# A change to a kernel

A Trainium2 kernel in raw Bass. Each change is traced through the code before it is run; then its result is given, and at the end why.

## The inputs

From the reference program:

~~~python
kernel_name = 'mk_macaron_d2_jaxref_r8_bc59e0'
~~~

The reference program's inputs, by name, type and shape:

~~~text
L0_attn_x: float32 [8, 256, 128]
L0_attn_w_in: float32 [8, 16, 16]
L0_attn_b_in: float32 [8, 16]
L0_attn_w_a: float32 [8, 16, 16]
L0_attn_b_a: float32 [8, 16]
L0_attn_a_param: float32 [128]
L0_ffn_Wr: float32 [8, 128]
L0_ffn_W1: float32 [8, 512, 128]
L0_ffn_b1: float32 [8, 512]
L0_ffn_W2: float32 [8, 128, 512]
L0_ffn_b2: float32 [8, 128]
L1_attn_Wqkv: float32 [128, 384]
L1_attn_bqkv: float32 [384]
L1_attn_Wproj: float32 [128, 128]
L1_attn_bproj: float32 [128]
L1_attn_w1: float32 [1, 32]
L1_attn_b1: float32 [32]
L1_attn_w2: float32 [32, 16]
L1_attn_b2: float32 [16]
L1_attn_c_param: float32 []
L1_attn_L_multiplier: float32 []
L1_ffn_Wqkv: float32 [6, 128, 3072]
L1_ffn_q_scale: float32 [6, 64]
L1_ffn_k_scale: float32 [6, 64]
L1_ffn_Wo: float32 [6, 1024, 128]
L1_ffn_ln_g: float32 [6, 128]
L1_ffn_ln_b: float32 [6, 128]
L1_ffn_W1: float32 [6, 128, 682]
L1_ffn_b1: float32 [6, 682]
L1_ffn_W2: float32 [6, 341, 128]
L1_ffn_b2: float32 [6, 128]
~~~

## The kernel

This version passes the check below. Parts that the changes do not touch are left out, as marked.

~~~python
import numpy as np
import concourse.bass as bass
from concourse import mybir
from contextlib import ExitStack
FP32 = mybir.dt.float32
BF16 = mybir.dt.bfloat16
FP32R = mybir.dt.float32r
ALU = mybir.AluOpType
ACT = mybir.ActivationFunctionType
AX = mybir.AxisListType
P = 128
B, T = 8, 256
# ... lines 13 to 16 left out
BIG = 1.0e30
# ... lines 18 to 21 left out
NH, HD, BW = 16, 8, 32
HV = HD + 2
INIT_L = 512.0
DEPTH, HEADS, DH, WIN = 6, 16, 64, 32
INNER = HEADS * DH
DI = int(P * 4 * 2 / 3)
HG = 4
# ... lines 29 to 40 left out
def layer_norm_block(nc, res, src, dst, add_shifted=None):
    bank, avg, eps = res["bank"], res["avg"], res["eps"]
    with ExitStack() as ctx:
# ... lines 44 to 56 left out
        with nc.Block() as block:
            @block.tensor
            def _(pe):
                for c in range(NC):
                    if add_shifted is not None:
# ... lines 62 to 69 left out
            def _(dve):
                if add_shifted is not None:
# ... lines 72 to 120 left out
def moe_phase(nc, res, d, M, XN):
    bank, ident = res["bank"], res["ident"]
    with ExitStack() as ctx:
# ... lines 124 to 151 left out
        up, act_d, down, weighed, added = sem("moe_up"), sem("moe_act"), sem("moe_down"), sem("moe_weighed"), sem("moe_added")
# ... lines 153 to 156 left out
        with nc.Block() as block:
# ... lines 158 to 176 left out
            def _(act):
                act.wait_ge(dch, 2)
                nc.scalar.activation(pr[:, :, :], lg[:, :, :], ACT.Exp).then_inc(lgd, 1)
                for q in range(TILES // 4):
                    act.wait_ge(combT_d, q + 1)
                    nc.scalar.activation(combT[:, q * CH:(q + 1) * CH], bank[1 + q][0:EXPERTS, :],
                                         ACT.Copy).then_inc(combT_e, 1)
            @block.vector
            def _(dve):
# ... lines 186 to 190 left out
                L = bank[0][:, 0:TE].rearrange("p (t e) -> p t e", e=EXPERTS)
# ... lines 192 to 220 left out
        with nc.Block() as block:
# ... lines 222 to 236 left out
            def _(pe):
# ... lines 238 to 245 left out
                def out(e, par, c, first):
# ... lines 247 to 252 left out
                    i.then_inc(down, 1)
# ... lines 254 to 267 left out
            def _(act):
                def gelus(e, par, c, first):
                    if not (first and c < 2 and par == 0):
                        act.wait_ge(down, idx(e, c) - 1)
                    if c == 0:
                        act.wait_ge(w_ld[par], (e - par) * 24 + 48)
                    for f in range(FB):
                        act.wait_ge(up, idx(e, c) * FB + (f + 1))
                        nc.scalar.activation(H[:, c % 2, f * CH:(f + 1) * CH], bank[f][:, :], ACT.Gelu,
                                             bias=bb[:, par, f:f + 1]).then_inc(act_d, 1)
                def pair(k, first):
                    for par in range(2):
                        for c in range(NC):
                            gelus(k * 2 + par, par, c, first)
# ... lines 282 to 285 left out
            def _(dve):
                def weigh(k, par, c, first):
                    e = k * 2 + par
                    if c == 0:
                        dve.wait_ge(cb_ld[par], k * 16 + 16)
                        dve.wait_ge(w_ld[par], k * 48 + 48)
                    dve.wait_ge(down, idx(e, c) + 1)
                    if not (first and par == 0 and c < 2):
                        dve.wait_ge(added, idx(e, c) - 1)
                    nc.vector.scalar_tensor_tensor(out=tmp[:, c % 2, :], in0=bank[4 + c % 2][:, :],
                                                   scalar=bb[:, par, FB:FB + 1], in1=cbc[:, par, c * CH:(c + 1) * CH],
                                                   op0=ALU.add, op1=ALU.mult).then_inc(weighed, 1)
                for par in range(2):
                    for c in range(NC):
                        weigh(0, par, c, True)
                with dve.Fori(1, EXPERTS // 2) as k:
                    for par in range(2):
                        for c in range(NC):
                            weigh(k, par, c, False)
# ... lines 305 to 321 left out
    bank = res["bank"]
# ... lines 323 to 430 left out
def local_transformer_phase(nc, res, d, X):
    bank, avg, eps, ident = res["bank"], res["avg"], res["eps"], res["ident"]
    A, TB, V_, PT_, F_, W_ = bank[0:2], bank[2], bank[2], bank[5], bank[6], bank[7]
# ... lines 434 to 437 left out
    with ExitStack() as ctx:
# ... lines 439 to 463 left out
        vv = sb("lt_vv", [P, 2, 2, HG * DH])
# ... lines 465 to 477 left out
        qkp, sqd, rotd, padd, ssd, qkd, tT, tE = [[sem(f"lt_{n}{t}") for t in range(2)] for n in (
            "qkp", "sqd", "rotd", "padd", "ssd", "qkd", "tT", "tE")]
        vmd, lnd, y0d, newt, rnd = [sem("lt_" + n) for n in ("vmd", "lnd", "y0d", "newt", "rnd")]
        simd, mskd, mxd, expd, rdd, pnd = [sem("lt_" + n) for n in ("simd", "mskd", "mxd", "expd", "rdd", "pnd")]
        ptT, ptE, pvd, oTe, wod, xup = [sem("lt_" + n) for n in ("ptT", "ptE", "pvd", "oTe", "wod", "xup")]
        vp, vE, vst, xcd, xsd = [sem("lt_" + n) for n in ("vp", "vE", "vst", "xcd", "xsd")]
# ... lines 484 to 486 left out
        fg, fgd, fa, fhd, fy, fx = [sem("lt_f" + n) for n in ("g", "gd", "a", "hd", "y", "x")]
# ... lines 488 to 499 left out
        def high_group(act, layer, j):
            act.wait_ge(wrld[j], layer * 16 + 16)
            nc.scalar.activation(wh[:, j * GROUPCOLS:(j + 1) * GROUPCOLS], wraw[:, j, :], ACT.Copy).then_inc(whigh, 1)
# ... lines 503 to 506 left out
        def high_up(act, layer):
# ... lines 508 to 510 left out
            nc.scalar.activation(w1h[:, :], w1[:, :], ACT.Copy).then_inc(w1high, 1)
# ... lines 512 to 514 left out
        with nc.Block() as block:
            @block.sync
            def _(sp):
# ... lines 518 to 522 left out
                sp.dma_start(d["v_scratch"][:, 0:WIN, :].rearrange("n p c -> p n c"),
                             vv[0:WIN, :, :, :].rearrange("p n t c -> p (n t) c")).then_inc(ist, 16)
# ... lines 525 to 548 left out
            def _(pool):
                nc.gpsimd.memset(vv[0:WIN, :, :, :], 0.0).then_inc(ipad, 1)
# ... lines 551 to 554 left out
        def unit(layer, s):
            while s < 0:
                layer, s = layer - 1, s + UL
            while s >= UL:
                layer, s = layer + 1, s - UL
            if isinstance(layer, int) and not 0 <= layer < DEPTH:
                return None
            return layer, s
        def back(u, k):
            return unit(u[0], u[1] - k)
        def ahead(u, k):
            return unit(u[0], u[1] + k) or (DEPTH - 1, UL - 1)
        def pair(layer, p):
            u = unit(layer, p * UP)
            return u and (u[0], u[1] // UP)
        def chunk(layer, s, after):
            return None if (s - after) % UP else pair(layer, (s - after) // UP)
        def next_layer(layer, s, after, j):
            u = unit(layer, s - after - j)
            return None if u is None or u[1] or (isinstance(layer, int) and layer == DEPTH) else u[0] + 1
        def upto(eng, s, u, n=1, per=1):
            if u is not None:
                eng.wait_ge(s, u[0] * (UL * per) + (u[1] * per + n))
        def upto_pair(eng, s, c, n=1, per=1):
            if c is not None:
                eng.wait_ge(s, c[0] * (NP * per) + (c[1] * per + n))
        def level(eng, u):
            if u is None or isinstance(u[0], int):
# ... lines 583 to 587 left out
        def stream(eng, slot, tail):
            for s in range(UL):
                slot(0, s)
            for layer in range(1, DEPTH):
                for s in range(UL):
                    slot(layer, s)
            for s in range(tail):
                slot(DEPTH, s)
# ... lines 596 to 601 left out
        with nc.Block() as block:
            @block.sync
            def _(sp):
                def spread(u):
                    k = u[1] % 4
                    upto(sp, vE, u)
                    rows = d["v_scratch"][k, WIN:WIN + T, :]
                    sp.dma_start(rows.rearrange("(t p) c -> p t c", t=2), vv[:, u[1] % 2, :, :]).then_inc(vst, 16)
                    upto(sp, vst, u, 16, 16)
                    for r in range(2):
                        windows = bass.AP(tensor=rows.tensor, offset=k * (WIN + T) * HG * DH + r * 2 * DH,
                                          ap=[[HG * DH, 2 * WIN], [WIN * HG * DH, 8], [1, 2 * DH]])
                        sp.dma_start(vw[64 * r:64 * r + 64, k, :, :], windows).then_inc(vld[k], 16)
                def reload(layer, s):
                    later = running(layer)
                    if s == 17:
                        for j in range(GJ):
                            sp.wait_ge(wlow, layer * GJ + (j + 1))
                            load_group(sp, layer + 1, j)
                    if later and 2 <= s < 2 + GJ:
                        upto(sp, wod, unit(layer, s - 2 - GJ))
                        load_output_group(sp, layer, s - 2)
                    if later and s == 6:
                        sp.wait_ge(w1low, layer)
                        load_columns(sp, w1, "lt_w1", layer, 0, w1ld)
                    if later and s == 8:
                        sp.wait_ge(fn2, layer * NP)
                        load_columns(sp, fva, "lt_fv", layer, 0, fvald)
# ... lines 630 to 636 stand in the diff
                        sp.wait_ge(fx, layer * (4 * NP))
                        load_columns(sp, fvo, "lt_fv", layer, 2, fvold)
# ... lines 639 to 650 stand in the diff
            def _(pe):
                def project(u, t):
                    j, half = u[1] % GJ, batch(u) % 2
                    x = xh[:, half, t, :], xl[:, half, t, :]
                    if j == 0:
                        pe.wait_ge(xsd, u[0] * B + (batch(u) + 1))
                    if u[1] < GJ:
                        pe.wait_ge(wlow, u[0] * GJ + (j + 1))
                    upto(pe, sqd[t], back(u, 1))
                    upto(pe, rotd[t], back(u, 1), 2, 2)
                    c = slice(j * GROUPCOLS, j * GROUPCOLS + 512)
                    exact_product(nc, A[t][:, :], x, (wh[:, c], wl[:, c])).then_inc(qkp[t], 1)
# ... lines 663 to 677 stand in the diff
                                            (xh[:, half, t, :], xl[:, half, t, :]), (wh[:, c], wl[:, c]))
                    ins.then_inc(vp, 1)
                def scores(u):
                    par = u[1] % 2
                    here, read, taken = level(pe, u), level(pe, back(u, 1)), level(pe, back(u, 3))
                    pe.wait_ge(xsd, 1)
                    pe.wait_ge(tE[0], here)
                    pe.wait_ge(tE[1], here)
                    if read is not None:
                        pe.wait_ge(mskd, read)
                    if taken is not None:
                        pe.wait_ge(oTe, taken)
# ... lines 690 to 699 left out
                def turn_weights(u):
                    pe.wait_ge(vld[u[1] % 4], u[0] * (UL * 8) + (u[1] // 4 * 32 + 32))
                    if u[1] % UP == 5:
                        upto_pair(pe, fgd, pair(u[0], (u[1] - 13) // UP), 2, 3)
                    upto(pe, pnd, u)
                    upto(pe, ptE, back(u, 1))
# ... lines 706 to 709 left out
                def weigh(u):
                    k = u[1] % 4
                    read, taken, turned = level(pe, ahead(u, 2)), level(pe, back(u, 1)), level(pe, u)
                    pe.wait_ge(xsd, 1)
                    pe.wait_ge(ptE, turned)
                    if taken is not None:
                        pe.wait_ge(oTe, taken)
                    if read is not None:
# ... lines 718 to 727 left out
                    ins.then_inc(pvd, 1)
                def merge(u):
# ... lines 730 to 733 left out
                    if j == 0 and unit(u[0], u[1] - 1):
# ... lines 735 to 739 left out
                def mean(c):
                    upto_pair(pe, fhd, pair(c[0], c[1] - 1), 2, 3)
                    pe.wait_ge(xup, c[0] * (2 * B) + (4 * c[1] + 4))
                    nc.tensor.matmul(two(F_[:, :]), avg[:, :], xs(c), start=True, stop=True).then_inc(fmean, 1)
                def variance(c):
                    upto_pair(pe, fhd, pair(c[0], c[1] - 1), 3, 3)
                    upto_pair(pe, fsq, c)
                    nc.tensor.matmul(F_[:, :], avg[:, :], sqf[:, :], start=True, stop=True).then_inc(fvar, 1)
                def gate(c, k):
                    o, n = DB[k]
                    upto_pair(pe, flo, c)
                    if k == 0:
                        upto_pair(pe, fx, pair(c[0], c[1] - 1), 4, 4)
                    elif k == 1:
                        upto(pe, ptE, unit(c[0], UP * c[1] + 12))
                    else:
                        upto_pair(pe, fgd, c, 1, 3)
# ... lines 757 to 759 left out
                    exact_product(nc, into[0:n, :], (w1h[:, DI + o:DI + o + n], w1l[:, DI + o:DI + o + n]),
                                  (rh[:, :], rl[:, :])).then_inc(fg, 1)
                def linear(c, k):
                    o, n = DB[k]
                    if k == 0:
                        upto_pair(pe, fgd, c, 3, 3)
                    elif k == 1:
                        upto_pair(pe, fhd, c, 1, 3)
                    else:
                        upto_pair(pe, fdev, pair(c[0], c[1] + 1), 1, 1)
                        if pair(c[0], c[1] + 1) is None:
                            upto_pair(pe, fhd, c, 2, 3)
                    exact_product(nc, F_[0:n, :], (w1h[:, o:o + n], w1l[:, o:o + n]), (rh[:, :], rl[:, :])).then_inc(fa, 1)
                def down(c):
                    upto_pair(pe, flog, pair(c[0], c[1] + 1), 1, 1)
                    if c[1] == 0:
                        pe.wait_ge(w2ld, c[0] * 16 + 16)
                    upto_pair(pe, fhd, c, 3, 3)
                    for k, (o, n) in enumerate(DB):
                        ins = nc.tensor.matmul(F_[:, :], w2[0:n, k * P:(k + 1) * P], hh[0:n, k, :], start=(k == 0), stop=(k == 2))
# ... lines 780 to 828 stand in the diff
                def square_of(u, t):
                    upto(act, qkp[t], u)
                    upto(act, ssd[t], back(u, 1))
                    nc.scalar.activation(sq[:, t, :], A[t][:, :], ACT.Square).then_inc(sqd[t], 1)
                def take_turned(u, t):
                    upto(act, tT[t], u)
                    upto(act, simd, back(u, 2))
                    nc.scalar.activation(qkT[:, u[1] % 2, :, WIN + t * P:WIN + (t + 1) * P],
                                         TB.rearrange("p (a n) -> p a n", a=4), ACT.Copy).then_inc(tE[t], 1)
                def first_guess(u):
                    par = u[1] % 2
                    upto(act, vmd, u)
                    nc.scalar.activation(y0[:, par, :], vm[:, par, :], ACT.Ln, scale=2.0 ** 20).then_inc(lnd, 1)
                    upto(act, lnd, u)
                    upto(act, rnd, back(u, 2))
                    nc.scalar.activation(y0[:, par, :], y0[:, par, :], ACT.Exp, scale=-0.5,
                                         bias=res["ln1024"][:, 0:1]).then_inc(y0d, 1)
                def exponentials(u, e):
                    par = u[1] % 2
                    upto(act, mxd, u)
                    upto(act, rdd, back(u, 2))
                    for c in range(4 * e, 4 * e + 4):
                        p = pb[:, u[1] % 4, c, :]
                        ins = nc.scalar.activation(p, p, ACT.Exp, bias=mx[:, par, c:c + 1], accum_out=sm[:, par, c:c + 1])
                    ins.then_inc(expd, 1)
                def take_weights(u):
                    upto(act, ptT, u)
# ... lines 856 to 861 stand in the diff
                    nc.scalar.activation(oT[:, u[1] % 2, :, :], O2, ACT.Copy).then_inc(oTe, 1)
                def square_deviation(c):
                    upto_pair(act, fdev, c)
                    nc.scalar.activation(sqf[:, :], dev[:, :], ACT.Square).then_inc(fsq, 1)
                def inverse_deviation(c):
                    upto_pair(act, fvar, c)
                    nc.scalar.activation(sqf[:, :], F_[:, :], ACT.Ln, bias=eps[:, 0:1]).then_inc(flog, 1)
                    upto_pair(act, flog, c)
                    upto_pair(act, flo, pair(c[0], c[1] - 1))
                    nc.scalar.activation(rs[:, :], sqf[:, :], ACT.Exp, scale=-0.5).then_inc(frs, 1)
                def high(c):
                    upto_pair(act, fn2, c)
                    upto_pair(act, fa, pair(c[0], c[1] - 1), 3, 3)
                    nc.scalar.activation(rh[:, :], rs[:, :], ACT.Copy).then_inc(fhi, 1)
                def gelus(c):
# ... lines 877 to 883 stand in the diff
                    nc.scalar.preload_act_table_set("natural_log_exp_and_others")
                def slot(L, s):
                    u0, u1, u2, u3, u5 = unit(L, s), unit(L, s - 1), unit(L, s - 2), unit(L, s - 3), unit(L, s - 5)
                    if s == 15 and running(L):
# ... lines 888 to 921 stand in the diff
                        high_group(act, next_layer(L, s, 30, 1), 1)
                    if next_layer(L, s, 30, 2) is not None:
                        high_group(act, next_layer(L, s, 30, 2), 2)
                    if next_layer(L, s, 30, 3) is not None:
                        high_group(act, next_layer(L, s, 30, 3), 3)
                nc.scalar.preload_act_table_set("natural_log_exp_and_others")
                stream(act, slot, 10)
            @block.vector
            def _(dve):
                def table(u, t, cs):
                    o = (2 * t + cs) * 2 * DH
# ... lines 933 to 935 left out
                def sine(u, t):
                    upto(dve, sqd[t], u)
                    upto(dve, padd[t], back(u, 1))
                    a4 = A[t][:, :].rearrange("p (w h u c) -> p w h u c", w=2, u=2, c=DH // 2)
                    o4 = t2[:, t, :].rearrange("p (w h u c) -> p w h u c", w=2, u=2, c=DH // 2)
                    s4 = table(u, t, 1).rearrange("p (w u c) -> p w u c", w=2, u=2).unsqueeze(2).to_broadcast([P, 2, HG, 2, DH // 2])
                    nc.vector.tensor_tensor(o4, a4[:, :, :, ::-1, :], s4, ALU.mult).then_inc(rotd[t], 1)
                def cosine(u, t):
                    upto(dve, sqd[t], u)
                    upto(dve, tT[t], back(u, 2))
                    c3 = table(u, t, 0).rearrange("p (w c) -> p w c", w=2).unsqueeze(2).to_broadcast([P, 2, HG, DH])
                    nc.vector.tensor_tensor(t1[:, u[1] % 2, t, :].rearrange("p (w h c) -> p w h c", w=2, c=DH),
                                            A[t][:, :].rearrange("p (w h c) -> p w h c", w=2, c=DH), c3, ALU.mult).then_inc(rotd[t], 1)
                def lengths(u, t):
                    upto(dve, sqd[t], u)
                    nc.vector.tensor_reduce(ss[:, u[1] % 2, 8 * t:8 * t + 8], sq[:, t, :].rearrange("p (h c) -> p h c", c=DH),
                                            AX.X, ALU.add).then_inc(ssd[t], 1)
                def floor(u):
                    upto(dve, ssd[0], u)
                    upto(dve, ssd[1], u)
                    upto(dve, rnd, back(u, 2))
                    nc.vector.tensor_tensor(vm[:, u[1] % 2, :], ss[:, u[1] % 2, :], res["tiny"][:, :], ALU.max).then_inc(vmd, 1)
                def mask_scores(u):
                    upto(dve, simd, u)
                    upto(dve, ptT, back(u, 4))
                    nc.vector.tensor_tensor(pb[:, u[1] % 4, :, :].rearrange("p (e g) k -> p e g k", e=2), S2,
                                            mask[:, :, :].unsqueeze(1).to_broadcast([P, 2, 4, 2 * WIN]), ALU.add).then_inc(mskd, 1)
                def maxima(u):
                    upto(dve, mskd, u)
                    upto(dve, expd, back(u, 2), 2, 2)
                    nc.vector.tensor_reduce(mx[:, u[1] % 2, :], pb[:, u[1] % 4, :, :], AX.X, ALU.max, negate=True).then_inc(mxd, 1)
                def inverse_sums(u):
# ... lines 968 to 978 stand in the diff
                        x = X[lo:lo + 64, batch(u) * XS + sh:batch(u) * XS + sh + T]
                        nc.vector.tensor_tensor(x, W_[lo:lo + 64, 0:T], x, ALU.add).then_inc(xup, 1)
                def deviation(c):
                    upto_pair(dve, fmean, c)
                    nc.vector.tensor_tensor(two(dev[:, :]), xs(c), two(F_[:, :]), ALU.subtract).then_inc(fdev, 1)
                def normalise(c):
                    upto_pair(dve, frs, c)
                    if c[1] == 0:
                        dve.wait_ge(fvald, c[0] * 16 + 16)
                    nc.vector.tensor_tensor(rs[:, :], dev[:, :], rs[:, :], ALU.mult).then_inc(fn1, 1)
                    upto_pair(dve, fn1, c)
                    nc.vector.tensor_scalar(rs[:, :], rs[:, :], fva[:, 0:1], fva[:, 1:2], ALU.mult, ALU.add).then_inc(fn2, 1)
                def product(c, k):
                    o, n = DB[k]
                    if c[1] == 0 and k == 0:
                        dve.wait_ge(fvlld, c[0] * 16 + 16)
                    upto_pair(dve, fa, c, k + 1, 3)
                    upto_pair(dve, fgd, c, k + 1, 3)
                    upto_pair(dve, fy, pair(c[0], c[1] - 1))
                    nc.vector.scalar_tensor_tensor(out=hh[0:n, k, :], in0=F_[0:n, :], scalar=fvl[0:n, k:k + 1],
                                                   in1=gl[0:n, k, :], op0=ALU.add, op1=ALU.mult).then_inc(fhd, 1)
                def update(c):
                    if c[1] == 0:
                        dve.wait_ge(fvold, c[0] * 16 + 16)
                    upto_pair(dve, fy, c)
                    for i in range(2):
                        for lo, sh in ((0, 0), (64, 1)):
                            b = 2 * c[1] + i
                            x = X[lo:lo + 64, b * XS + sh:b * XS + sh + T]
# ... lines 1008 to 1054 stand in the diff
            def _(pool):
                def split_batch(layer, b):
                    half = b % 2
                    x = X[:, b * XS:b * XS + T]
                    nc.gpsimd.tensor_copy(xh[:, half, :, :].rearrange("p t n -> p (t n)"), x).then_inc(xcd, 1)
                    nc.gpsimd.tensor_copy(xc[:, :], x).then_inc(xcd, 1)
                    pool.wait_ge(xcd, layer * (2 * B) + (2 * b + 2))
                    nc.gpsimd.tensor_tensor(xl[:, half, :, :].rearrange("p t n -> p (t n)"), xc[:, :],
                                            xh[:, half, :, :].rearrange("p t n -> p (t n)").bitcast(FP32),
                                            ALU.subtract).then_inc(xsd, 1)
                def next_batch(u):
                    if u[1] % GJ == 1:
                        n = unit(u[0], u[1] - 1 + GJ)
                        if n is None:
                            return
                        read, c = level(pool, back(u, 2)), pair(n[0] - 1, n[1] // UP)
                        ready = c and level_pair(pool, c)
                        pool.wait_ge(xsd, 1)
                        if read is not None:
                            pool.wait_ge(vp, read)
                        if ready is not None:
# ... lines 1076 to 1081 left out
                def newton(u):
                    par = u[1] % 2
                    upto(pool, y0d, u)
                    nc.gpsimd.tensor_tensor(ya[:, par, :], y0[:, par, :], y0[:, par, :], ALU.mult).then_inc(newt, 1)
                    upto(pool, newt, u, 1, 3)
                    nc.gpsimd.tensor_tensor(yb[:, par, :], ya[:, par, :], vm[:, par, :], ALU.mult).then_inc(newt, 1)
                    upto(pool, newt, u, 2, 3)
                    nc.gpsimd.tensor_tensor(ya[:, par, :], yb[:, par, :], res["three"][:, :], ALU.subtract).then_inc(newt, 1)
                    upto(pool, newt, u, 3, 3)
                    nc.gpsimd.tensor_tensor(rn[:, par, :], ya[:, par, :], y0[:, par, :], ALU.mult).then_inc(rnd, 1)
                def normalise_qk(u, t):
                    upto(pool, rnd, u)
                    upto(pool, padd[t], u)
                    o = t1[:, u[1] % 2, t, :].rearrange("p (h c) -> p h c", c=DH)
                    nc.gpsimd.tensor_tensor(o, o, rn[:, u[1] % 2, 8 * t:8 * t + 8].unsqueeze(2).to_broadcast([P, 8, DH]),
                                            ALU.mult).then_inc(qkd[t], 1)
                def normalise_weights(u):
                    upto(pool, rdd, u)
                    o = pb[:, u[1] % 4, :, :]
                    nc.gpsimd.tensor_tensor(o, o, rd[:, u[1] % 2, :].unsqueeze(2).to_broadcast([P, 8, 2 * WIN]),
                                            ALU.mult).then_inc(pnd, 1)
                def low(c):
                    upto_pair(pool, fhi, c)
# ... lines 1105 to 1129 stand in the diff
                        low_group(pool, next_layer(L, s, 30, 1), 1)
                    if next_layer(L, s, 30, 2) is not None:
                        low_group(pool, next_layer(L, s, 30, 2), 2)
                    if next_layer(L, s, 30, 3) is not None:
                        low_group(pool, next_layer(L, s, 30, 3), 3)
                split_batch(0, 0)
                stream(pool, slot, 9)
        clear(nc, sems)
def fire_attention_phase(nc, res, d, M, XN):
    bank, ident = res["bank"], res["ident"]
    C = 3 * P
    GA, GT = 12, 4
    RM = T + 4 * (T // 4 - 1)
    ROFF = RM - T
    with ExitStack() as ctx:
# ... lines 1145 to 1167 left out
        vv = sb("fa_vv", [P, 2, 2, NH, HV])
        S = sb("fa_S", [P, 4, 512])
# ... lines 1170 to 1178 left out
        with nc.Block() as block:
# ... lines 1180 to 1191 left out
            def _(pool):
                nc.gpsimd.memset(w2[:, :], 0.0).then_inc(zd, 1)
                nc.gpsimd.memset(vv[:, :, :, :, :], 1.0)
# ... lines 1195 to 1269 left out
        ptT, ptE, pvd = [sem("fa_" + n) for n in ("ptT", "ptE", "pvd")]
        xbd, projd, qE, kzd, vE = [sem("fa_" + n) for n in ("xbd", "projd", "qE", "kzd", "vE")]
# ... lines 1272 to 1274 left out
        def back(g, k):
            b, i = g
            i -= k
            while i < 0:
                b, i = b - 1, i + G2
            return None if isinstance(b, int) and b < 0 else (b, i)
        def upto(eng, s, q):
            if q is not None:
                eng.wait_ge(s, q[0] * G2 + (q[1] + 1))
# ... lines 1284 to 1286 left out
        def tile_end(q):
            if q is None or q[1] % GA not in (GT - 1, GA - 1):
# ... lines 1289 to 1294 left out
        def pipeline(eng, slot):
            for i in range(G2):
                slot((0, i), True)
            with eng.Fori(1, B // 2) as b:
                for i in range(G2):
                    slot((b, i), True)
            for i in range(YPR + 1):
                slot((B // 2, i), False)
        def at(g, k, live):
            q = back(g, k)
            return q if q is not None and (live or q[0] == B // 2 - 1 and isinstance(q[0], int)) else None
        with nc.Block() as block:
            @block.gpsimd
            def _(pool):
                def slot(g, live):
# ... lines 1310 to 1315 left out
                    if q is not None:
# ... lines 1317 to 1321 left out
                pipeline(pool, slot)
            @block.tensor
            def _(pe):
                def slot(g, live):
                    if live and g[1] % GA == 1:
                        par = g[1] // GA
                        pe.wait_ge(xbd, g[0] * 2 + (par + 1))
                        if par or not isinstance(g[0], int):
                            pe.wait_ge(kzd, (g[0] * 2 + par) * 4)
                            pe.wait_ge(vE, g[0] * 2 + par)
# ... lines 1332 to 1340 left out
                    if q is not None:
                        upto(pe, expd, q)
                        upto(pe, ptE, back(q, 2))
# ... lines 1344 to 1348 left out
                    if q is not None:
# ... lines 1350 to 1352 left out
                        upto(pe, addd, back(q, 2))
# ... lines 1354 to 1358 left out
                    if tl is not None:
# ... lines 1360 to 1363 left out
                    if tl is not None:
# ... lines 1365 to 1368 left out
                    if q is not None:
# ... lines 1370 to 1372 left out
                        if first:
                            tb = tile_end((q[0], q[1] - q[1] % GA + (GT - 1 if t == 0 else GA - 1)))
                            upto_tile(pe, ond, tb, 1)
                            pe.wait_ge(vE, q[0] * 2 + (par + 1))
                        for k in range(nh):
                            o = bank[4][:, (h0 + k) * HV:(h0 + k + 1) * HV]
                            for kt in range(t + 1):
                                ins = nc.tensor.matmul(o, pT[:, q[1] % 2, k * (t + 1) + kt, :], vv[:, par, kt, h0 + k, :],
                                                       start=(kt == 0), stop=(kt == t), skip_group_check=True)
                        ins.then_inc(pvd, 1)
                pipeline(pe, slot)
            @block.scalar
            def _(act):
                def slot(g, live):
# ... lines 1387 to 1392 left out
                    if q is not None:
                        upto(act, ptT, q)
                        upto(act, pvd, back(q, 2))
                        nc.scalar.activation(pT[:, q[1] % 2, :, :], bank[2 + q[1] % 2][:, :].rearrange("p (h q) -> p h q", h=4),
                                             ACT.Copy).then_inc(ptE, 1)
                    q = at(g, SIM, live)
                    if q is not None:
# ... lines 1400 to 1403 left out
                    if tl is not None:
                        upto_tile(act, oTd, tl)
                        nc.scalar.activation(oT[:, :], bank[5][:, 0:P], ACT.Copy).then_inc(oTe, 1)
                    tl = tile_end(at(g, YPR, live))
                    if tl is not None:
# ... lines 1409 to 1411 left out
                pipeline(act, slot)
            @block.vector
            def _(dve):
                def slot(g, live):
                    i, par = g[1] % GA, g[1] // GA
                    if live and i == 1:
                        dve.wait_ge(projd, g[0] * 4 + (2 * par + 2))
                        nc.vector.tensor_tensor(vv[:, par, :, :, 0:HD],
                                                bank[7][:, 0:T].rearrange("p (t h c) -> p t h c", t=2, h=NH),
                                                bv[:, :].rearrange("p (h c) -> p h c", h=NH).unsqueeze(1)
                                                .to_broadcast([P, 2, NH, HD]), ALU.add).then_inc(vE, 1)
# ... lines 1423 to 1432 left out
                    if q is not None:
# ... lines 1434 to 1436 left out
                        upto(dve, ptT, back(q, 4))
# ... lines 1438 to 1443 left out
                    if tl is not None:
                        o = bank[4][:, 0:NH * HV].rearrange("p (h c) -> p h c", h=NH)
                        upto(dve, pvd, q)
# ... lines 1447 to 1453 left out
                    if tl is not None:
# ... lines 1455 to 1457 left out
                pipeline(dve, slot)
# ... lines 1459 to 1463 left out
        ps = ctx.enter_context(nc.psum_tensor("ps", [P, 8, 512], FP32))
        bank = [ps[:, i, :] for i in range(8)]
# ... lines 1466 to 1533 left out
def mask_constants():
# ... lines 1535 to 1537 left out
    first, later = [np.where(m, 0.0, -BIG) for m in (own | prev & (q >= WIN), own | prev)]
    return np.concatenate([first, first, later, later], 1).astype(np.float32)
# ... lines 1540 to 1592 left out
~~~

## The check

Each version is built for the chip and then run in the instruction-level simulator with its race detector on. The run must end, and the outputs must be finite and agree with the reference within bounds. A version can fail by a data race, a semaphore race, a deadlock, NaN or inf, wrong values, a read of memory that it has not written, or a refusal by the build. The simulator fills memory that was never written with NaN and refuses most reads of bytes that still belong to an earlier tile.

## Change 1, to the kernel above

~~~diff
--- before.py
+++ after.py
@@ -630,7 +630,7 @@
                     if later and s == 10:
                         sp.wait_ge(fgd, layer * (3 * NP))
                         load_columns(sp, fvg, "lt_fv", layer, 6, fvgld)
-                    if later and s == 14:
+                    if later and s == 15:
                         sp.wait_ge(fhd, layer * (3 * NP))
                         load_columns(sp, fvl, "lt_fv", layer, 3, fvlld)
                     if later and s == 16:
@@ -639,12 +639,12 @@
                         sp.wait_ge(fy, layer * NP)
                         load_columns(sp, w2, "lt_w2", layer, 0, w2ld)
                 def slot(L, s):
-                    u2 = unit(L, s - 2)
+                    u1 = unit(L, s - 1)
                     if not isinstance(L, int) or L < DEPTH:
                         reload(L, s)
-                    if u2:
-                        spread(u2)
-                stream(sp, slot, 2)
+                    if u1:
+                        spread(u1)
+                stream(sp, slot, 1)
                 for j in range(GJ):
                     sp.wait_ge(wrld[j], 16 * (DEPTH + 1))
             @block.tensor
@@ -663,15 +663,15 @@
                 def turn(u, t):
                     upto(pe, qkd[t], u)
                     if t == 0:
-                        upto(pe, vE, back(u, 1))
+                        upto(pe, tE[1], back(u, 1))
                     else:
-                        upto(pe, tE[0], u)
+                        upto(pe, vE, ahead(u, 1))
                     for q in range(4):
                         ins = nc.tensor.transpose(TB[:, q * P:(q + 1) * P], t1[:, u[1] % 2, t, q * P:(q + 1) * P], ident[:, :])
                     ins.then_inc(tT[t], 1)
                 def values(u):
                     j, half = u[1] % GJ, batch(u) % 2
-                    upto(pe, tE[1], u)
+                    upto(pe, tE[0], back(u, 1))
                     c = slice(j * GROUPCOLS + 512, (j + 1) * GROUPCOLS)
                     for t in range(2):
                         ins = exact_product(nc, V_[:, t * HG * DH:(t + 1) * HG * DH],
@@ -780,49 +780,51 @@
                     ins.then_inc(fy, 1)
                 def slot(L, s):
                     u0, u1, u2, u5 = unit(L, s), unit(L, s - 1), unit(L, s - 2), unit(L, s - 5)
-                    c = chunk(L, s, 23)
-                    if c:
-                        down(c)
                     if u5:
                         turn_weights(u5)
+                    if u0:
+                        project(u0, 0)
+                    if u1:
+                        values(u1)
                     c = chunk(L, s, 18)
                     if c:
-                        linear(c, 0)
+                        linear(c, 1)
+                    if u5:
+                        weigh(u5)
+                    if u2:
+                        turn(u2, 1)
+                    c = chunk(L, s, 17)
+                    if c:
+                        gate(c, 0)
                     c = chunk(L, s, 13)
                     if c:
                         mean(c)
                     if u0:
-                        project(u0, 0)
                         project(u0, 1)
-                    c = chunk(L, s, 18)
-                    if c:
-                        linear(c, 1)
-                    if u2:
-                        turn(u2, 1)
-                    if u5:
-                        weigh(u5)
                     c = chunk(L, s, 17)
                     if c:
                         gate(c, 1)
-                    c = chunk(L, s, 17)
-                    if c:
-                        gate(c, 0)
-                    c = chunk(L, s, 21)
-                    if c:
-                        linear(c, 2)
                     c = chunk(L, s, 14)
                     if c:
                         variance(c)
-                    if u2:
-                        values(u2)
-                        scores(u2)
                     if u5:
                         merge(u5)
-                    c = chunk(L, s, 17)
-                    if c:
-                        gate(c, 2)
                     if u1:
                         turn(u1, 0)
+                    c = chunk(L, s, 17)
+                    if c:
+                        gate(c, 2)
+                    c = chunk(L, s, 21)
+                    if c:
+                        linear(c, 2)
+                    if u2:
+                        scores(u2)
+                    c = chunk(L, s, 17)
+                    if c:
+                        linear(c, 0)
+                    c = chunk(L, s, 23)
+                    if c:
+                        down(c)
                 stream(pe, slot, 16)
             @block.scalar
             def _(act):
@@ -856,6 +858,11 @@
                     upto(act, pvd, back(u, 2))
                     nc.scalar.activation(pT[:, u[1] % 2, :, :], PT_.rearrange("p (c q) -> p c q", c=4),
                                          ACT.Copy).then_inc(ptE, 1)
+                def take_values(u):
+                    upto(act, vp, u)
+                    upto(act, vst, back(u, 2), 16, 16)
+                    upto(act, pvd, back(u, 4))
+                    nc.scalar.activation(vv[:, u[1] % 2, :, :], V_.rearrange("p (t c) -> p t c", t=2), ACT.Copy).then_inc(vE, 1)
                 def take_output(u):
                     upto(act, pvd, u)
                     upto(act, wod, back(u, 2))
@@ -877,7 +884,7 @@
                     if c[1] == 0:
                         act.wait_ge(fvgld, c[0] * 16 + 16)
                     for k, (o, n) in enumerate(DB):
-                        upto_pair(act, fg, c, (2, 1, 3)[k], 3)
+                        upto_pair(act, fg, c, (1, 2, 3)[k], 3)
                         upto_pair(act, fhd, pair(c[0], c[1] - 1), k + 1, 3)
                         into = PT_ if k == 1 else F_
                         nc.scalar.activation(gl[0:n, k, :], into[0:n, :], ACT.Gelu, bias=fvg[0:n, k:k + 1]).then_inc(fgd, 1)
@@ -888,34 +895,36 @@
                         high_up(act, L)
                     if u5:
                         take_weights(u5)
+                    if u1:
+                        first_guess(u1)
                     c = chunk(L, s, 16)
                     if c:
                         high(c)
-                    c = chunk(L, s, 14)
-                    if c:
-                        square_deviation(c)
+                    if u1:
+                        take_values(u1)
                     if u0:
                         square_of(u0, 0)
-                    if u1:
-                        first_guess(u1)
+                    if u5:
+                        take_output(u5)
                     if u2:
                         take_turned(u2, 1)
+                    c = chunk(L, s, 13)
+                    if c:
+                        square_deviation(c)
+                    if u3:
+                        exponentials(u3, 0)
                     if u0:
                         square_of(u0, 1)
-                    if u5:
-                        take_output(u5)
+                    c = chunk(L, s, 17)
+                    if c:
+                        gelus(c)
                     c = chunk(L, s, 14)
                     if c:
                         inverse_deviation(c)
-                    if u3:
-                        exponentials(u3, 0)
-                    c = chunk(L, s, 17)
-                    if c:
-                        gelus(c)
+                    if u1:
+                        take_turned(u1, 0)
                     if u3:
                         exponentials(u3, 1)
-                    if u1:
-                        take_turned(u1, 0)
                     if next_layer(L, s, 30, 0) is not None:
                         high_group(act, next_layer(L, s, 30, 0), 0)
                     if next_layer(L, s, 30, 1) is not None:
@@ -968,11 +977,6 @@
                     upto(dve, expd, u, 2, 2)
                     upto(dve, pnd, back(u, 2))
                     nc.vector.reciprocal(rd[:, u[1] % 2, :], sm[:, u[1] % 2, :]).then_inc(rdd, 1)
-                def take_values(u):
-                    upto(dve, vp, u)
-                    upto(dve, vst, back(u, 2), 16, 16)
-                    upto(dve, pvd, back(u, 4))
-                    nc.vector.tensor_copy(vv[:, u[1] % 2, :, :], V_.rearrange("p (t c) -> p t c", t=2)).then_inc(vE, 1)
                 def update_x(u):
                     upto(dve, wod, u)
                     for lo, sh in ((0, 0), (64, 1)):
@@ -1008,47 +1012,44 @@
                             nc.vector.scalar_tensor_tensor(out=x, in0=F_[lo:lo + 64, i * T:(i + 1) * T], scalar=fvo[lo:lo + 64, 0:1],
                                                            in1=x, op0=ALU.add, op1=ALU.add).then_inc(fx, 1)
                 def slot(L, s):
-                    u0, u1, u2, u3, u4, u5 = unit(L, s), unit(L, s - 1), unit(L, s - 2), unit(L, s - 3), unit(L, s - 4), unit(L, s - 5)
-                    c = chunk(L, s, 18)
-                    if c:
-                        product(c, 0)
-                    if u1:
-                        lengths(u1, 0)
-                    c = chunk(L, s, 13)
-                    if c:
-                        deviation(c)
-                    c = chunk(L, s, 15)
-                    if c:
-                        normalise(c)
-                    if u1:
-                        lengths(u1, 1)
-                    if u4:
-                        inverse_sums(u4)
-                    if u1:
-                        floor(u1)
-                    c = chunk(L, s, 20)
-                    if c:
-                        product(c, 1)
+                    u0, u2, u3, u5 = unit(L, s), unit(L, s - 2), unit(L, s - 3), unit(L, s - 5)
                     if u3:
                         maxima(u3)
-                    c = chunk(L, s, 23)
-                    if c:
-                        update(c)
+                    c = chunk(L, s, 22)
+                    if c:
+                        product(c, 2)
+                    if u0:
+                        lengths(u0, 0)
+                        sine(u0, 0)
+                    c = chunk(L, s, 13)
+                    if c:
+                        deviation(c)
                     if u0:
                         cosine(u0, 0)
-                        sine(u0, 0)
+                    c = chunk(L, s, 20)
+                    if c:
+                        product(c, 1)
+                    if u0:
+                        lengths(u0, 1)
+                        cosine(u0, 1)
+                    c = chunk(L, s, 15)
+                    if c:
+                        normalise(c)
                     if u2:
-                        take_values(u2)
+                        mask_scores(u2)
+                    c = chunk(L, s, 17)
+                    if c:
+                        product(c, 0)
                     if u0:
-                        cosine(u0, 1)
+                        floor(u0)
                         sine(u0, 1)
-                    c = chunk(L, s, 21)
-                    if c:
-                        product(c, 2)
+                    c = chunk(L, s, 23)
+                    if c:
+                        update(c)
+                    if u3:
+                        inverse_sums(u3)
                     if u5 and u5[1] % GJ == GJ - 1:
                         update_x(u5)
-                    if u2:
-                        mask_scores(u2)
                 dve.wait_ge(fvlld, 16)
                 stream(dve, slot, 16)
             @block.gpsimd
@@ -1105,25 +1106,24 @@
                     upto_pair(pool, fa, pair(c[0], c[1] - 1), 3, 3)
                     nc.gpsimd.tensor_tensor(rl[:, :], rs[:, :], rh[:, :].bitcast(FP32), ALU.subtract).then_inc(flo, 1)
                 def slot(L, s):
-                    u0, u1, u2, u4 = unit(L, s), unit(L, s - 1), unit(L, s - 2), unit(L, s - 4)
+                    u0, u1, u4 = unit(L, s), unit(L, s - 1), unit(L, s - 4)
                     if s == 15 and running(L):
                         low_up(pool, L)
-                    if u2:
-                        normalise_qk(u2, 1)
                     if u0:
                         next_batch(u0)
                     if u1:
+                        newton(u1)
+                        normalise_qk(u1, 0)
                         add_turned(u1, 1)
                     if u4:
                         normalise_weights(u4)
-                    c = chunk(L, s, 16)
-                    if c:
-                        low(c)
-                    if u1:
-                        newton(u1)
-                        normalise_qk(u1, 0)
                     if u0:
                         add_turned(u0, 0)
+                    if u1:
+                        normalise_qk(u1, 1)
+                    c = chunk(L, s, 16)
+                    if c:
+                        low(c)
                     if next_layer(L, s, 30, 0) is not None:
                         low_group(pool, next_layer(L, s, 30, 0), 0)
                     if next_layer(L, s, 30, 1) is not None:
~~~

### Trace

1. Diff hunks, in order.
 - SP reload: the `fvl` load moves from s==14 to s==15 (sems `fhd`, `fvlld`).
 - SP slot: `spread` runs on u1 instead of u2, tail 1.
 - PE `turn`/`values`: the waits guarding bank 2 (`TB` and `V_`) change among `tE[0]`, `tE[1]`, `vE`.
 - PE slot: reordered; `values` on u1, `linear(c,0)` at 17, `down` last.
 - ACT: gains `take_values` (bank 2 to `vv`, `vE`); `gelus` waits `fg` as (1,2,3); slot reordered, `square_deviation` at 13.
 - DVE: loses `take_values`; `lengths`/`floor` on u0, `inverse_sums` on u3, products at 17, 20, 22.
 - Pool slot: reordered, `normalise_qk(u1, 1)`.

2. Bank 2 order. In PE slot s the users are `values(s-1)`, `turn(s-2,1)`, `turn(s-1,0)`. Before `values(s-1)` comes `turn(s-2,0)` from slot s-1; its reader signals `tE[0]`, and `upto(pe, tE[0], back(u, 1))` names unit s-2. Before `turn(s-2,1)` comes `values(s-1)`; `upto(pe, vE, ahead(u, 1))` names s-1. Before `turn(s-1,0)` comes `turn(s-2,1)`; `upto(pe, tE[1], back(u, 1))` names s-2. All three match. First trip: `back` gives None for unit 0, and the bank is untouched. Last: for (5,31) `ahead` falls back to `(DEPTH - 1, UL - 1)`, so `vE` is asked for its full count, which ACT reaches in slot (6,0).

3. `take_values` on ACT. ScalarE may read PSUM, and the copy computes in fp32. Its three waits moved with it: `vp`, `vst` two back, `pvd` four back. Is `pvd` of unit s-5 a cycle in slot s? PE issues `values(s-1)`, then `weigh(s-5)`, then `turn(s-2,1)`, the first to wait for `vE(s-1)`. `weigh` needs `ptE(s-5)`, which `take_weights(u5)` gives ahead of `take_values` on ACT, and `oTe(s-6)`, from slot s-1. No cycle. Lines 718 to 727 are left out, so a further wait there cannot be read; the visible `ahead(u, 2)` names s-3, whose mask ran in DVE slot s-1.

4. `vv`, scratch and `vw`. `spread(u)` follows `vE(u)`, hence `pvd(u-4)`, so the old `vw[k]` has been consumed and its window loads were waited on through `vld`. SP waits for each `vst` before its next store, so only one store counts on it at a time. ACT's wait names s-3, stored in SP slot s-2.

5. `xh`, `xl`, `wh` reuse. `next_batch` at unit 4b+1 waits `vp` for unit 4b-1, the last reader of that half, and `project` of that unit precedes it in PE order; matmuls complete in program order, as the Trainium skill states for TensorE. `high_group` shows only a `wrld` wait: what holds off readers of `wh`? At slot 30, group 0 was last read by `values(28)`; ACT has already passed `upto(act, vp, u)` for unit 29 in that slot. Group 3 at slot 33 follows `vp` of unit 32, after unit 31.

6. DVE in a middle slot s without chunks. `maxima(s-3)` needs the mask of slot s-1. `lengths`, `sine`, `cosine` on t=0 need `square_of(u0,0)`, which ACT issues after `take_values`. For t=1, `square_of(u0,1)` comes after `exponentials(u3,0)`, whose `mxd` opened the DVE slot. `cosine(u0,1)` needs `tT[1]` of s-2, and `turn(u2,1)` precedes `project(u0,1)` on PE. `mask_scores(u2)` needs scores late in PE slot s; before it stands `turn(u1,0)`, needing Pool's `newton(s-1)`, fed by `floor` in DVE slot s-1 and `first_guess` early in ACT slot s. `inverse_sums(u3)` needs `exponentials(u3,1)` at the ACT end, after `take_turned(u1,0)`. The chain runs forward.

7. Buffers shared by the moved DVE work: `ss` and `vm` alternate by parity; `floor` waits `ssd` (same-engine read after write) and `rnd` two back. `sq` is kept by `ssd` one back; A[0] and A[1] by `sqd` and both `rotd` counts, whichever of sine and cosine goes first. `sm`, `rd`, `mx` keep their `rdd`, `pnd`, `expd` waits.

8. Pool. `add_turned(u1,1)` needs `sine(·,1)` of DVE slot s-1; `normalise_qk(u1,1)` waits `rnd` and `padd[1]`. `normalise_weights(s-4)` needs `inverse_sums` of slot s-1. PE's `turn(s-2,1)` gets its `qkd[1]` from slot s-1. The body of `add_turned` is left out.

9. Chunk slot 17, pair p. PE issues gate 0, gate 1, gate 2, then `linear(c,0)`; `fg` counts 1, 2, 3, matching the new tuple. Gate 2 waits for the first gelu. ACT reaches `gelus` after `take_output(u5)` and `take_turned(u2,1)`, so PE's merge and `turn(u1,0)` between the gates are not held by work behind `gelus`. Gate 1 takes bank 5 after `ptE(8p+12)`, and `turn_weights(8p+13)` in slot 18 waits `fgd` 2. `linear(c,0)` waits `fgd` 3, the gelus of gates 0 and 2 having read bank 6. `product(c,0)` stands after `mask_scores`, whose scores precede `linear(c,0)` on PE.

10. Bank 6 across pairs. In slot 8p+13, `mean(c)` waits for product 1 of the preceding pair (slot 8p+12), then `linear(c-1,2)` waits `fdev` of c. In slot 8p+14, `variance(c)` waits `fhd` 3, from product 2 early in that DVE slot; `inverse_deviation` follows. In slot 8p+15, `down(c-1)` waits `flog` of c, already met; `update` follows `fy`, and gate 0 waits `fx`. `square_deviation` at 13 waits `fdev`; PE's read of its `sqf` was covered by the earlier pair's `fvar`, and ACT's own Exp on it by `fn2`, which `high` waits for.

11. Reload and tails. Last pair of a layer: product 2 lands at s=14, so the s==15 wait on `fhd` is met before `spread(14)` matters; `fvl` is next read at slot 17 behind `fvlld`. At s==16, `fx` and `fy` come from slot 15. Tails: PE and DVE need s=15 (16 slots), ACT `gelus` s=9 (10), Pool `low` s=8 (9), SP s=0 (1). Names used in every new slot are unpacked there.

12. No fault stands on the printed lines. The riskiest new access is `values(u1)` writing bank 2 between two turns, closed by `upto(pe, tE[0], back(u, 1))` with `upto(pe, vE, ahead(u, 1))` after it. The second risk, a slot deadlock through `pvd`, is closed by the place of `weigh(u5)` ahead of `turn(u2, 1)`. What remains is the waits on left-out lines, as in `weigh` and `high_up`. The forecast is a pass.

Verdict before the run: it passes the check (chance of passing: 88 in 100).

### Result

The version failed with a data race.

~~~text
PsumBankConflict: PSUM bank conflict (core 0): PE WRITE(ps) and the earlier Activation READ(ps) both use PSUM bank 2, partitions 0-31, and nothing orders them: the earlier instruction is Activation instruction #347 and engine PE is only synchronized with Activation instructions through #346.
Prior Instruction I-26774 : ACT Activation wait:S[lt_vp_8]>=1 out=[dt.float32@lt_vv_8_set:[[1024, 128], [1, 512]]] in=[dt.float32@ps_set+1024:[[4096, 128], [1, 512]], 0, 1, 0] func=ActivationFunctionType.Copy  update:S[lt_vE_8]++1
Current Instruction I-4130 :  PE Matmult wait:S[lt_qkd0_8]>=1 out=[dt.float32@ps_set+1024:[[4096, 128], [1, 128]]] in=[dt.float32@ident_set:[[128, 128], [1, 128]], dt.float32@lt_t1_8_set:[[2048, 128], [1, 128]]] start_tensor_calc=True stop_tensor_calc=True is_transpose=True tile_size=(128, 128) tile_position=(0, 0) 
~~~

## Trying a fix

The message names the PE transpose that waits `lt_qkd0_8` >= 1, which is `turn(u, 0)` for unit 0 in slot 1. The Activation read is `take_values` of unit 0, waiting `lt_vp_8` >= 1 and raising `lt_vE_8`. Both use bank 2. In slot 1 PE issues `values(u1)` and then `turn(u1, 0)`, because `u2` is None. The changed wait `upto(pe, tE[1], back(u, 1))` is then empty, and the `vE` wait inside `turn(u2, 1)` never ran. Step 2 missed this use. The tail has the same slip: in slot (6,1), `turn` of (5,31) at t=1 follows its own t=0 turn with no `values` between, and clamped `vE` says nothing of `tE[0]`. Each turn must wait for both possible earlier readers; elsewhere the added waits repeat ones already made.

~~~diff
--- before.py
+++ after.py
@@ -665,6 +665,8 @@
                     if t == 0:
                         upto(pe, tE[1], back(u, 1))
+                        upto(pe, vE, u)
                     else:
                         upto(pe, vE, ahead(u, 1))
+                        upto(pe, tE[0], u)
                     for q in range(4):
                         ins = nc.tensor.transpose(TB[:, q * P:(q + 1) * P], t1[:, u[1] % 2, t, q * P:(q + 1) * P], ident[:, :])
~~~

Unit 0's first turn now waits for `vE` 1, and the last unit's second turn for its full `tE[0]` count. In slot 1 `take_values` needs only `vp`, already issued on PE. In slot (6,0) `take_turned` stands after its own `tT[0]`, so neither wait closes a cycle. In middle slots both counts were already required. The remaining risk is a second fault in the reordered chunk work or behind a left-out wait, which the early stop hid. Chance of passing: 86 in 100.

The patched version passed the check.

The run confirms that with both waits added the program passes; it was not run on a chip. The patch cures the fault and gives up no part of the change. "Each turn must wait for both possible earlier readers" is too strong: unit 0 lacks only `vE`. "The tail has the same slip" overstates: `weigh(u5)` already waits for a `ptE` that ACT likely gives after the last `take_turned` at t=0. No run tested the `tE[0]` line alone.

## Why change 1 failed

The deciding rule is from the Trainium skill: a TensorE write and a ScalarE read on one bank and quadrant must be ordered, since the two at the same time raise `PSUM_COLLISION`. Before the change `values(u2)` followed both turns of its unit, so the first turn had no earlier user of bank 2. On a chip the turn could also overwrite values before they are copied into `vv`; whether timing makes them meet is not run.

The trace in hindsight. The forecast of a pass for the change was wrong. Step 2 failed: "First trip: `back` gives None for unit 0, and the bank is untouched." That holds for `values` of unit 0, but was assumed for the turn as well. Writing out PE slot 1 would have shown it.

Step 2's last trip was also argued unsoundly: for the final unit `ahead` falls back to the unit itself, while the preceding user is its own turn with t=0, whose reader signals `tE[0]`. Full `vE` does not cover that. The order likely held all the same, through `weigh`'s `ptE` wait, though the body of `level`, which gives its count, is left out; the patched version states it directly.

Step 3 named `turn(s-2,1)` as the first waiter on `vE(s-1)` without noting that slot 1 has none, and step 12 rested on this pair of waits.

To carry over. When a pipeline's order of users of one PSUM bank changes, write out the users in the first and last slots and check that each is still ordered after its real predecessor's reader, by its own wait or an earlier one, above all where `back` gives None or `ahead` falls back.
